# A change to a kernel

A Trainium2 kernel in Tile for eight cores. Each change is traced through the code before it is run; then its result is given, and at the end why.

## The inputs

From the reference program:

~~~python
kernel_name = 'mk_conv_preact_d2_conv_nchw32_r4_3a4aba'
~~~

The reference program's inputs, by name, type and shape, before any split over the cores:

~~~text
x: bfloat16 [8, 32, 128, 128]
L0_conv_weight: bfloat16 [32, 32, 3, 3]
L0_conv_bias: bfloat16 [32]
L1_conv_weight1: bfloat16 [32, 32, 36]
L1_conv_weight2: bfloat16 [32, 32, 36]
~~~

## The kernel

This version passes the check below. Lines that stand in the diff are not repeated here, as marked.

~~~python
from contextlib import ExitStack
import numpy as np
from concourse import mybir
import concourse.bass as bass
from concourse.libnrt import PhysicalAddress, get_dma_mask_from_physical, logical_to_physical_core_id
A = mybir.AluOpType
AF = mybir.ActivationFunctionType
X = mybir.AxisListType.X
BF = mybir.dt.bfloat16
F32 = mybir.dt.float32
F16 = mybir.dt.float16
EPS = 1e-5
TAPS = [
    ((1, 1), [(0, 1.0)]),
    ((1, 2), [(15, 0.0317460335791111), (22, 0.9682539701461792)]),
    ((1, 0), [(18, 0.01587301678955555), (19, 0.01587301678955555), (25, 0.4841269850730896), (26, 0.4841269850730896)]),
    ((2, 1), [(16, 0.007936508394777775), (17, 0.02380952425301075), (23, 0.2420634925365448), (24, 0.726190447807312)]),
    ((0, 1), [(20, 0.02380952425301075), (21, 0.007936508394777775), (27, 0.726190447807312), (28, 0.2420634925365448)]),
]
def input_shard_spec():
    return {}
# ... lines 22 to 72 stand in the diff
        S.activation(warm[:], epsb[:], AF.Sqrt)
        ones = T([128, 128], F32, "ones")
# ... lines 75 to 112 stand in the diff
        sw1 = T([32, 1], F32, "sw1")
# ... lines 114 to 120 stand in the diff
        isw = T([128, 1], F32, "isw")
        V.reciprocal(out=isw[:], in_=swb[:])
# ... lines 123 to 220 stand in the diff
        nm = T([128, 2], F32, "nm")
        V.tensor_tensor(out=va[:], in0=mx[:, :, 0], in1=mean, op=A.subtract)
# ... lines 223 to 235 stand in the diff
        V.tensor_scalar(out=qa[:], in0=r1[:], scalar1=isx[:], scalar2=127.0, op0=A.mult, op1=A.mult)
        qb = T([128, 2], F32, "qb")
        for s in range(2):
            V.scalar_tensor_tensor(out=qb[:, s:s + 1], in0=nm[:, s:s + 1], scalar=qa[:, s:s + 1], in1=c1536[:], op0=A.mult, op1=A.add)
        qah = T([128, 2, 2], F32, "qah")
        qbh = T([128, 2, 2], F32, "qbh")
        for e in range(2):
# ... lines 243 to 382 stand in the diff
                dphys = logical_to_physical_core_id(base, arm.node_id_4, trn_type="TRN2")
                pa = PhysicalAddress.from_phys(dphys)
                mask = get_dma_mask_from_physical(arm.pa.phys, dphys)
                if r == 0:
                    store(ob[s][:], 0)
# ... lines 388 to 409 stand in the diff
~~~

## The check

Each version is built for the chip and then run in the instruction-level simulator with its race detector on. The run must end, and the outputs must be finite and agree with the reference within bounds. A version can fail by a data race, a semaphore race, a deadlock, NaN or inf, wrong values, a read of memory that it has not written, or a refusal by the build. The simulator fills memory that was never written with NaN and refuses most reads of bytes that still belong to an earlier tile. Tile gives a tile its slot at its first write; tiles of one tag take their slots in the order in which the code first writes them, while other ready work may be reordered; a deadlock over slots is found when the kernel is built. The race detector takes semaphore waits and drains, with what follows from them, as order. Queue order serves between TensorE's matmuls and transposes, except in the row-tile case below; on another engine it does not order a compute instruction's write after an earlier compute instruction's read, whatever the distance. It also counts as data races, when nothing orders them, two engines on one PSUM bank and 32-partition quadrant, reads included; two matmuls from different row tiles of one tiling mode into one bank and quadrant; and two Pool instructions in which different Q7 cores both read or both write the same 16 partitions, the cores being counted from each operand's start partition. A wait on an engine's compute instruction covers its earlier compute instructions. Most reads of SBUF or PSUM bytes last written under another tensor's name are refused, padding included.

## Change 1, to the kernel above

~~~diff
--- before.py
+++ after.py
@@ -22,51 +22,57 @@
 def _consts():
     k = np.arange(128)
     mg1 = (k[:, None] // 2 == k[None] // 2) / 16.0
-    mg2 = ((k[:, None] % 64) // 2 == (k[None] % 64) // 2) / 32.0
-    mi2 = (k[:, None] % 64 == k[None] % 64) / 16.0
+    mg2 = ((k[:, None] % 32) // 2 == (k[None] % 32) // 2) / 64.0
+    mi2 = (k[:, None] % 32 == k[None] % 32) / 32.0
     return np.concatenate([mg1, mg2, mi2], 1).astype(np.float32)
 def kernel(tc, ins, outs):
     nc = tc.nc
     x, w0, b0, w1, w2 = (ins[k] for k in ("x", "L0_conv_weight", "L0_conv_bias", "L1_conv_weight1", "L1_conv_weight2"))
     o = outs[0]
     V, S, G, PE = nc.vector, nc.scalar, nc.gpsimd, nc.tensor
-    pid = nc.partition_id()
-    prev = (pid + 7) % 8
-    nxt = (pid + 1) % 8
+    ET = mybir.EngineType
     cn = nc.inline_tensor(_consts())
     with ExitStack() as es:
         sb = es.enter_context(tc.sbuf_pool(name="sb", bufs=1))
         tp = es.enter_context(tc.sbuf_pool(name="tp", bufs=2))
-        pc = es.enter_context(tc.tile_pool(name="pc", bufs=3, space=bass.MemoryType.PSUM))
-        pm = es.enter_context(tc.tile_pool(name="pm", bufs=2, space=bass.MemoryType.PSUM))
+        t4 = es.enter_context(tc.sbuf_pool(name="t4", bufs=4))
+        pc = es.enter_context(tc.tile_pool(name="pc", bufs=8, space=bass.MemoryType.PSUM))
         def T(shape, dt, name):
             return sb.tile(shape, dt, name=name)
-        def small():
-            return pm.tile([128, 512], F32, name="pm")
+        def bank():
+            return pc.tile([128, 512], F32, name="pc")
+        pid = nc.sync.partition_id()
+        prev = (pid + 7) % 8
+        nxt = (pid + 1) % 8
+        es.enter_context(tc.manual_schedule(engines={ET.PE, ET.DVE, ET.Activation, ET.Pool, ET.SP}))
         wn0 = T([32, 32, 9], BF, "wn0")
         wn = T([64, 32, 36], BF, "wn")
         bn = T([32, 1], BF, "bn")
         cst = T([128, 384], F32, "cst")
         S.dma_start(out=wn0[:], in_=w0.rearrange("o i a b -> o i (a b)"))
+        S.dma_start(out=bn[:], in_=b0.rearrange("(o u) -> o u", u=1))
         S.dma_start(out=cst[:], in_=cn[:, :])
-        S.dma_start(out=wn[0:32], in_=w1[:, :, :])
-        S.dma_start(out=wn[32:64], in_=w2[:, :, :])
-        S.dma_start(out=bn[:], in_=b0.rearrange("(o u) -> o u", u=1))
         mg1, mg2, mi2 = (cst[:, 128 * i:128 * i + 128] for i in range(3))
         xq = [T([128, 22, 128], BF, f"xq{s}") for s in range(2)]
-        xr = [T([128, 2, 12, 128], BF, f"xr{s}") for s in range(2)]
+        xr = [T([128, 4, 8, 128], BF, f"xr{s}") for s in range(2)]
         xvs = [x[4 * s:4 * s + 4].rearrange("b c h w -> (b c) h w") for s in range(2)]
+        xps = [x[4 * s:4 * s + 4].rearrange("b c h w -> c b h w") for s in range(2)]
         for s in range(2):
             nc.sync.dma_start(out=xq[s][:, 3:19, :], in_=xvs[s][:, bass.ds(pid * 16, 16), :])
         for s in range(2):
             nc.sync.dma_start(out=xq[s][:, 0:3, :], in_=xvs[s][:, bass.ds(prev * 16 + 13, 3), :])
             nc.sync.dma_start(out=xq[s][:, 19:22, :], in_=xvs[s][:, bass.ds(nxt * 16, 3), :])
-        for s in range(2):
-            xp = x[4 * s:4 * s + 4].rearrange("(rp i) c h w -> (i c) rp h w", i=2)
-            nc.sync.dma_start(out=xr[s][0:64, :, 2:12, :], in_=xp[:, :, bass.ds(pid * 16, 10), :])
-            nc.sync.dma_start(out=xr[s][64:128, :, 0:10, :], in_=xp[:, :, bass.ds(pid * 16 + 6, 10), :])
-            nc.sync.dma_start(out=xr[s][0:64, :, 0:2, :], in_=xp[:, :, bass.ds(prev * 16 + 14, 2), :])
-            nc.sync.dma_start(out=xr[s][64:128, :, 10:12, :], in_=xp[:, :, bass.ds(nxt * 16, 2), :])
+            if s == 0:
+                nc.sync.dma_start(out=wn[0:32], in_=w1[:, :, :])
+                nc.sync.dma_start(out=wn[32:64], in_=w2[:, :, :])
+        for s in range(2):
+            d, xp = xr[s], xps[s]
+            nc.sync.dma_start(out=d[0:32, :, 2:8, :], in_=xp[:, :, bass.ds(pid * 16, 6), :])
+            nc.sync.dma_start(out=d[32:64], in_=xp[:, :, bass.ds(pid * 16 + 2, 8), :])
+            nc.sync.dma_start(out=d[64:96], in_=xp[:, :, bass.ds(pid * 16 + 6, 8), :])
+            nc.sync.dma_start(out=d[96:128, :, 0:6, :], in_=xp[:, :, bass.ds(pid * 16 + 10, 6), :])
+            nc.sync.dma_start(out=d[0:32, :, 0:2, :], in_=xp[:, :, bass.ds(prev * 16 + 14, 2), :])
+            nc.sync.dma_start(out=d[96:128, :, 6:8, :], in_=xp[:, :, bass.ds(nxt * 16, 2), :])
         epsb = T([128, 1], F32, "epsb")
         G.memset(epsb[:], EPS)
         warm = T([128, 1], F32, "warm")
@@ -75,38 +81,21 @@
         G.memset(ones[:], 1.0)
         ident = T([128, 128], F32, "ident")
         G.affine_select(out=ident[:], in_=ones[:], pattern=[[-1, 128]], base=0, channel_multiplier=1, compare_op=A.is_equal, fill=0.0)
-        eb = T([64, 128], BF, "eb")
-        G.memset(eb[:], 0.0)
-        ef = T([64, 128], F16, "ef")
-        G.memset(ef[:], 0.0)
-        for g in range(2):
-            idg = ident[32 * g:32 * g + 32, 32 * g:32 * g + 32]
-            for c in (0, 96):
-                G.tensor_copy(eb[32 * g:32 * g + 32, c:c + 32], idg)
-                if g == 0:
-                    G.tensor_copy(ef[0:32, c:c + 32], idg)
+        idb = T([128, 128], BF, "idb")
+        G.tensor_copy(idb[:], ident[:])
+        idh = T([32, 32], F16, "idh")
+        G.tensor_copy(idh[:], ident[0:32, 0:32])
         sel = T([32, 4, 32], F32, "sel")
-        for g in range(4):
-            G.tensor_copy(sel[:, g, :], ident[0:32, 0:32])
-        mtab = T([128, 2, 8], F32, "mtab")
-        G.memset(mtab[:], 1.0)
-        G.memset(mtab[:, 0, 0:1], 0.0)
-        G.memset(mtab[:, 1, 7:8], 0.0)
-        mk = T([128, 2], F32, "mk")
-        G.tensor_copy(mk[:], mtab[:, :, bass.ds(pid, 1)].rearrange("p a u -> p (a u)"))
-        cmk = T([128, 2], F32, "cmk")
-        G.tensor_scalar(out=cmk[:], in0=mk[:], scalar1=-1.0, scalar2=1.0, op0=A.mult, op1=A.add)
-        cmq = T([128, 2], F32, "cmq")
-        G.tensor_scalar(out=cmq[:], in0=cmk[:], scalar1=0.0, scalar2=1536.0, op0=A.mult, op1=A.add)
+        G.tensor_copy(sel[:], ident[0:32, 0:32].unsqueeze(1).to_broadcast([32, 4, 32]))
         c1536 = T([128, 1], F32, "c1536")
         G.memset(c1536[:], 1536.0)
-        zero = T([128, 48], F32, "zero")
+        zero = T([128, 64], F32, "zero")
         G.memset(zero[:], 0.0)
         Q = [T([128, 22, 130], F16, f"q{s}") for s in range(2)]
-        Y = [T([128, 2, 12, 130], BF, f"y{s}") for s in range(2)]
+        Y = [T([128, 4, 8, 130], BF, f"y{s}") for s in range(2)]
         C1 = [T([128, 18, 130], BF, f"c1_{s}") for s in range(2)]
         RL = [T([128, 18, 130], BF, f"rl{s}") for s in range(2)]
-        C2 = [T([128, 2, 8, 128], BF, f"c2_{s}") for s in range(2)]
+        C2 = [T([128, 4, 512], BF, f"c2_{s}") for s in range(2)]
         for s in range(2):
             G.memset(Q[s][:, :, 0:130:129], 1536.0)
             G.memset(RL[s][:, :, 0:130:129], 0.0)
@@ -114,7 +103,7 @@
         V.tensor_reduce(out=sw1[:], in_=wn0[:].rearrange("p a b -> p (a b)"), axis=X, op=A.max, apply_absolute_value=True)
         dsw = T([32, 32], F32, "dsw")
         V.tensor_scalar(out=dsw[:], in0=ident[0:32, 0:32], scalar1=sw1[:], scalar2=None, op0=A.mult)
-        psw = small()
+        psw = bank()
         PE.matmul(psw[:, 0:32], ones[0:32, :], dsw[:], start=True, stop=True)
         swb = T([128, 1], F32, "swb")
         V.reduce_max(out=swb[:], in_=psw[:, 0:32], axis=X)
@@ -123,98 +112,104 @@
         MAG = 12582912.0
         qf = T([32, 9, 32], F32, "qf")
         qn = T([32, 9, 32], F16, "qn")
-        G.tensor_scalar(out=isw[:], in0=isw[:], scalar1=127.0, scalar2=None, op0=A.mult)
-        G.tensor_scalar(out=qf[:], in0=wn0[:].rearrange("p i t -> p t i"), scalar1=isw[0:32, :], scalar2=MAG, op0=A.mult, op1=A.add)
-        G.tensor_scalar(out=qf[:], in0=qf[:], scalar1=-MAG, scalar2=None, op0=A.add)
-        V.tensor_scalar(out=qn[:], in0=qf[:], scalar1=127.0, scalar2=-127.0, op0=A.min, op1=A.max)
+        V.tensor_scalar(out=isw[:], in0=isw[:], scalar1=127.0, scalar2=None, op0=A.mult)
+        V.tensor_scalar(out=qf[:], in0=wn0[:].rearrange("p i t -> p t i"), scalar1=isw[0:32, :], scalar2=MAG, op0=A.mult, op1=A.add)
+        V.tensor_scalar(out=qf[:], in0=qf[:], scalar1=-MAG, scalar2=127.0, op0=A.add, op1=A.min)
+        G.tensor_scalar(out=qn[:], in0=qf[:], scalar1=-127.0, scalar2=None, op0=A.max)
+        pid_g = nc.gpsimd.partition_id()
+        mtab = T([128, 2, 8], F32, "mtab")
+        G.memset(mtab[:], 1.0)
+        G.memset(mtab[:, 0, 0:1], 0.0)
+        G.memset(mtab[:, 1, 7:8], 0.0)
+        mk = T([128, 2], F32, "mk")
+        G.tensor_copy(mk[:], mtab[:, :, bass.ds(pid_g, 1)].rearrange("p a u -> p (a u)"))
+        cmk = T([128, 2], F32, "cmk")
+        G.tensor_scalar(out=cmk[:], in0=mk[:], scalar1=-1.0, scalar2=1.0, op0=A.mult, op1=A.add)
+        st1 = T([128, 2, 4], F32, "st1")
+        own = [xq[s][:, 3:19, :].rearrange("p h w -> p (h w)") for s in range(2)]
+        for s in range(2):
+            f = [tp.tile([128, 1024], BF, name=f"fold{k}") for k in range(2)]
+            ops = (A.max, A.min)
+            for k in range(2):
+                V.tensor_tensor(out=f[k][:], in0=own[s][:, 0:1024], in1=own[s][:, 1024:2048], op=ops[k])
+            n = 512
+            while n >= 128:
+                for k in range(2):
+                    V.tensor_tensor(out=f[k][:, 0:n], in0=f[k][:, 0:n], in1=f[k][:, n:2 * n], op=ops[k])
+                n //= 2
+            V.tensor_reduce(out=st1[:, s, 2:3], in_=f[0][:, 0:128], axis=X, op=A.max)
+            V.tensor_reduce(out=st1[:, s, 3:4], in_=f[1][:, 0:128], axis=X, op=A.min)
+        V.tensor_scalar(out=st1[:, :, 3], in0=st1[:, :, 3], scalar1=-1.0, scalar2=None, op0=A.mult)
+        WL0 = T([128, 9, 32], F16, "WL0")
+        WL = [T([128, 5, 32], BF, f"WLd{i}") for i in range(2)]
+        def spread(dst, src, row, e, taps):
+            p0 = bank()
+            for t in range(taps):
+                for g in range(4):
+                    PE.matmul(p0[32 * g:32 * g + 32, 32 * t:32 * t + 32], src[row:row + 32, t, :], e, start=True, stop=True)
+            S.activation(dst[:].rearrange("p t o -> p (t o)"), p0[:, 0:32 * taps], AF.Identity)
+        for s in range(2):
+            pf = bank()
+            for j in range(16):
+                PE.matmul(pf[:, 0:128], own[s][:, 128 * j:128 * j + 128], idb[:], start=j == 0, stop=j == 15)
+            jk = tp.tile([128, 2048], BF, name="jk")
+            S.activation(jk[:], own[s], AF.Square, scale=float(1.0 / np.sqrt(2048.0)), accum_out=st1[:, s, 1:2])
+            fs = tp.tile([128, 128], F32, name="fs")
+            S.activation(fs[:], pf[:, 0:128], AF.Identity, scale=1.0 / 2048)
+            pm1 = bank()
+            PE.matmul(pm1[:, 0:1], fs[:], ones[:, 0:1], start=True, stop=True)
+            S.activation(st1[:, s, 0:1], pm1[:, 0:1], AF.Identity)
+            if s == 0:
+                spread(WL0, qn, 0, idh[:], 9)
+        al1 = T([128, 8, 2, 4], F32, "al1")
+        alg = [T([128, 8, 4, 2], F32, f"alg{s}") for s in range(2)]
+        ali = [T([128, 8, 4, 6], F32, f"ali{s}") for s in range(2)]
+        alj = [T([128, 8, 4, 2], F32, f"alj{s}") for s in range(2)]
+        rb = [T([128, 8, 4, 512], BF, f"rb{s}") for s in range(2)]
+        ob = [T([128, 4, 512], BF, f"ob{s}") for s in range(2)]
+        bufs = [al1[:]] + [t[:] for l in (alg, ali, alj, rb) for t in l]
+        cc = es.enter_context(tc.collective(replica_groups=[list(range(8))], shared_outs=bufs, sems=21))
+        sem = list(cc.sems)
+        def exch(al, st, k):
+            cc.remote_dma_broadcast_einops(al, st, remote_sem=sem[k], repeat="R p f -> S p R f")
+            cc.wait_inc(sem[k], 16, acquire=[al])
+        def fl(ap):
+            return ap.rearrange("p r a b -> p r (a b)")
+        exch(fl(al1[:]), st1[:].rearrange("p s k -> p (s k)"), 0)
+        acc = T([64, 5, 32], F32, "acc")
+        kn = T([64, 5, 32], BF, "kn")
+        for n in range(4):
+            for t, (_, terms) in enumerate(TAPS):
+                if n < len(terms):
+                    k, c = terms[n]
+                    dst = kn[:, t, :] if n == len(terms) - 1 else acc[:, t, :]
+                    if n == 0:
+                        V.tensor_scalar(out=dst, in0=wn[:, :, k], scalar1=c, scalar2=None, op0=A.mult)
+                    else:
+                        V.scalar_tensor_tensor(out=dst, in0=wn[:, :, k], scalar=c, in1=acc[:, t, :], op0=A.mult, op1=A.add)
         bq = T([32, 2], F32, "bq")
         V.reduce_sum(out=bq[:, 1:2], in_=qn[:].rearrange("p t i -> p (t i)"), axis=X)
         G.tensor_scalar(out=bq[:, 1:2], in0=bq[:, 1:2], scalar1=-1536.0, scalar2=None, op0=A.mult)
         G.tensor_copy(bq[:, 0:1], bn[:])
-        pbq = small()
-        PE.matmul(pbq[:, 0:2], sel[:].rearrange("p g c -> p (g c)"), bq[:], start=True, stop=True)
-        bqs = T([128, 2], F32, "bqs")
-        S.activation(bqs[:], pbq[:, 0:2], AF.Identity)
-        WL0 = T([128, 9, 64], F16, "WL0")
-        def blockdiag(dst, src, row, e, taps):
-            p0 = pc.tile([128, 2, 512], F32, name="pc")
-            for t in range(taps):
-                for g in range(4):
-                    PE.matmul(p0[32 * g:32 * g + 32, t // 8, 64 * (t % 8):64 * (t % 8) + 64], src[row:row + 32, t, :], e[row:row + 32, 64 * (g % 2):64 * (g % 2) + 64], start=True, stop=True)
-            pf = p0[:].rearrange("p a b -> p (a b)")[:, 0:64 * taps]
-            S.activation(dst[:].rearrange("p t o -> p (t o)"), pf, AF.Identity)
-        blockdiag(WL0, qn, 0, ef, 9)
-        st1 = T([128, 2, 4], F32, "st1")
-        own = [xq[s][:, 3:19, :].rearrange("p h w -> p (h w)") for s in range(2)]
-        for s in range(2):
-            for op, k in ((A.max, 2), (A.min, 3)):
-                f = tp.tile([128, 1024], BF, name="fold")
-                V.tensor_tensor(out=f[:], in0=own[s][:, 0:1024], in1=own[s][:, 1024:2048], op=op)
-                n = 512
-                while n >= 128:
-                    V.tensor_tensor(out=f[:, 0:n], in0=f[:, 0:n], in1=f[:, n:2 * n], op=op)
-                    n //= 2
-                V.tensor_reduce(out=st1[:, s, k:k + 1], in_=f[:, 0:128], axis=X, op=op)
-            V.tensor_scalar(out=st1[:, s, 3:4], in0=st1[:, s, 3:4], scalar1=-1.0, scalar2=None, op0=A.mult)
-        def act_sum(s, fn, sc, k):
-            jk = tp.tile([128, 2048], BF, name="jk")
-            S.activation(jk[:], own[s], fn, scale=sc, accum_out=st1[:, s, k:k + 1])
-        act_sum(0, AF.Identity, 1.0 / 2048, 0)
-        act_sum(0, AF.Square, float(1.0 / np.sqrt(2048.0)), 1)
-        act_sum(1, AF.Square, float(1.0 / np.sqrt(2048.0)), 1)
-        f = T([128, 1024], F32, "gfold")
-        G.tensor_tensor(out=f[:], in0=own[1][:, 0:1024], in1=own[1][:, 1024:2048], op=A.add)
-        n = 512
-        while n >= 128:
-            G.tensor_tensor(out=f[:, 0:n], in0=f[:, 0:n], in1=f[:, n:2 * n], op=A.add)
-            n //= 2
-        V.reduce_sum(out=st1[:, 1, 0:1], in_=f[:, 0:128], axis=X)
-        V.tensor_scalar(out=st1[:, 1, 0:1], in0=st1[:, 1, 0:1], scalar1=1.0 / 2048, scalar2=None, op0=A.mult)
-        acc = T([64, 5, 32], F32, "acc")
-        kn = T([64, 5, 32], BF, "kn")
-        def disco():
-            for t, (_, terms) in enumerate(TAPS):
-                for n, (k, c) in enumerate(terms):
-                    last = n == len(terms) - 1
-                    dst = kn[:, t, :] if last else acc[:, t, :]
-                    if n == 0:
-                        V.tensor_scalar(out=dst, in0=wn[:, :, k], scalar1=c, scalar2=None, op0=A.mult)
-                    else:
-                        V.scalar_tensor_tensor(out=dst, in0=wn[:, :, k], scalar=c, in1=acc[:, t, :], op0=A.mult, op1=A.add)
-        WL = [T([128, 5, 64], BF, f"WL{i}") for i in range(2)]
-        al1 = T([128, 8, 2, 4], F32, "al1")
-        alg = [T([128, 8, 2, 2], F32, f"alg{s}") for s in range(2)]
-        ali = [T([128, 8, 4, 6], F32, f"ali{s}") for s in range(2)]
-        alj = [T([128, 8, 2, 2], F32, f"alj{s}") for s in range(2)]
-        rb = [T([128, 8, 2048], BF, f"rb{s}") for s in range(2)]
-        ob = [T([128, 2, 1024], BF, f"ob{s}") for s in range(2)]
-        bufs = [al1[:]] + [t[:] for l in (alg, ali, alj, rb) for t in l]
-        cc = es.enter_context(tc.collective(replica_groups=[list(range(8))], shared_outs=bufs, sems=23))
-        sem = list(cc.sems)
-        def exch(al, st, k):
-            cc.remote_dma_broadcast_einops(al, st, remote_sem=sem[k], repeat="R p f -> S p R f")
-            cc.wait_inc(sem[k], 16, acquire=[al])
-        exch(al1[:].rearrange("p r s k -> p r (s k)"), st1[:].rearrange("p s k -> p (s k)"), 0)
-        disco()
-        for i in range(2):
-            blockdiag(WL[i], kn, 32 * i, eb, 5)
         def moments(pref, mat, al):
-            k = al.shape[3]
-            pg = small()
-            PE.matmul(pg[:, 0:16 * k], mat, al.rearrange("p r s k -> p (r s k)"), start=True, stop=True)
-            mm = T([128, 2, 2], F32, pref + "mm")
-            V.tensor_reduce(out=mm[:], in_=pg[:, 0:16 * k].rearrange("p (r s k) -> p s k r", r=8, s=2)[:, :, 0:2, :], axis=X, op=A.add)
-            nv = T([128, 2], F32, pref + "nv")
-            for s in range(2):
-                V.scalar_tensor_tensor(out=nv[:, s:s + 1], in0=mm[:, s, 0:1], scalar=mm[:, s, 0:1], in1=mm[:, s, 1:2], op0=A.mult, op1=A.subtract)
-            sd = T([128, 2], F32, pref + "sd")
-            S.activation(sd[:], nv[:], AF.Sqrt, bias=epsb[:], scale=-1.0)
-            r = T([128, 2], F32, pref + "r")
+            n, k = al.shape[2], al.shape[3]
+            pg = bank()
+            PE.matmul(pg[:, 0:8 * n * k], mat, al.rearrange("p r s k -> p (r s k)"), start=True, stop=True)
+            mm = T([128, n, 2], F32, pref + "mm")
+            V.tensor_reduce(out=mm[:], in_=pg[:, 0:8 * n * k].rearrange("p (r s k) -> p s k r", r=8, s=n)[:, :, 0:2, :], axis=X, op=A.add)
+            nv = T([128, n], F32, pref + "nv")
+            V.tensor_tensor(out=nv[:], in0=mm[:, :, 0], in1=mm[:, :, 0], op=A.mult)
+            V.tensor_tensor(out=nv[:], in0=mm[:, :, 1], in1=nv[:], op=A.subtract)
+            sd = T([128, n], F32, pref + "sd")
+            S.activation(sd[:], nv[:], AF.Sqrt, bias=epsb[:])
+            return mm, sd
+        def recip(pref, sd, n):
+            r = T([128, n], F32, pref + "r")
             V.reciprocal(out=r[:], in_=sd[:])
-            return mm, r
+            return r
         mx = T([128, 2, 2], F32, "mx")
         V.tensor_reduce(out=mx[:], in_=al1[:, :, :, 2:4].rearrange("p r s k -> p s k r"), axis=X, op=A.max)
-        mm1, r1 = moments("g1", mg1, al1[:])
+        mm1, sd1 = moments("g1", mg1, al1[:])
         mean = mm1[:, :, 0]
         va = T([128, 2], F32, "va")
         vb = T([128, 2], F32, "vb")
@@ -223,13 +218,16 @@
         V.tensor_tensor(out=vb[:], in0=mx[:, :, 1], in1=mean, op=A.add)
         V.tensor_scalar(out=nm[:], in0=mean, scalar1=-1.0, scalar2=None, op0=A.mult)
         V.tensor_tensor(out=va[:], in0=va[:], in1=vb[:], op=A.max)
-        dg = T([128, 2, 128], F32, "dg")
-        for s in range(2):
-            V.tensor_scalar(out=dg[:, s, :], in0=ident[:], scalar1=va[:, s:s + 1], scalar2=r1[:, s:s + 1], op0=A.mult, op1=A.mult)
-        pd = small()
-        PE.matmul(pd[:, 0:256], ones[:], dg[:].rearrange("p s c -> p (s c)"), start=True, stop=True)
+        r1 = recip("g1", sd1, 2)
+        vm = T([128, 1], F32, "vm")
+        V.tensor_tensor(out=va[:], in0=va[:], in1=r1[:], op=A.mult)
+        V.tensor_tensor(out=vm[:], in0=va[:, 0:1], in1=va[:, 1:2], op=A.max)
+        dg = T([128, 128], F32, "dg")
+        V.tensor_scalar(out=dg[:], in0=ident[:], scalar1=vm[:], scalar2=None, op0=A.mult)
+        pd = bank()
+        PE.matmul(pd[:, 0:128], ones[:], dg[:], start=True, stop=True)
         sx = T([128, 1], F32, "sx")
-        V.reduce_max(out=sx[:], in_=pd[:, 0:256], axis=X)
+        V.reduce_max(out=sx[:], in_=pd[:, 0:128], axis=X)
         isx = T([128, 1], F32, "isx")
         V.reciprocal(out=isx[:], in_=sx[:])
         qa = T([128, 2], F32, "qa")
@@ -243,140 +241,175 @@
             G.tensor_scalar(out=qah[:, e, :], in0=qa[:], scalar1=mk[:, e:e + 1], scalar2=None, op0=A.mult)
             G.tensor_scalar(out=qbh[:, e, :], in0=qb[:], scalar1=-1536.0, scalar2=mk[:, e:e + 1], op0=A.add, op1=A.mult)
             G.tensor_scalar(out=qbh[:, e, :], in0=qbh[:, e, :], scalar1=1536.0, scalar2=None, op0=A.add)
+        pbq = bank()
+        PE.matmul(pbq[:, 0:2], sel[:].rearrange("p g c -> p (g c)"), bq[:], start=True, stop=True)
+        bqs = T([128, 2], F32, "bqs")
+        S.activation(bqs[:], pbq[:, 0:2], AF.Identity)
         sc = T([128, 1], F32, "sc")
         G.tensor_scalar(out=sc[:], in0=sx[:], scalar1=swb[:], scalar2=1.0 / 16129.0, op0=A.mult, op1=A.mult)
         bcor = T([128, 1], F32, "bcor")
         G.tensor_scalar(out=bcor[:], in0=bqs[:, 1:2], scalar1=sc[:], scalar2=bqs[:, 0:1], op0=A.mult, op1=A.add)
+        for i in range(2):
+            spread(WL[i], kn, 32 * i, idb[32 * i:32 * i + 32, 32 * i:32 * i + 32], 5)
         def quant(s):
             for lo, hi, a, b in ((3, 19, qa[:, s:s + 1], qb[:, s:s + 1]), (0, 3, qah[:, 0, s:s + 1], qbh[:, 0, s:s + 1]), (19, 22, qah[:, 1, s:s + 1], qbh[:, 1, s:s + 1])):
                 v = Q[s][:, lo:hi, 1:129]
                 V.tensor_scalar(out=v, in0=xq[s][:, lo:hi, :], scalar1=a, scalar2=b, op0=A.mult, op1=A.add)
                 V.tensor_scalar(out=v, in0=v, scalar1=1663.0, scalar2=1409.0, op0=A.min, op1=A.max)
-        stg = [T([128, 2, 2], F32, f"stg{s}") for s in range(2)]
-        bsg = [T([128, 2, 2, 6], F32, f"bsg{s}") for s in range(2)]
+        stg = [T([128, 4, 2], F32, f"stg{s}") for s in range(2)]
+        bsg = [T([128, 4, 6], F32, f"bsg{s}") for s in range(2)]
         def ex2(st, bs):
-            for rp in range(2):
-                V.bn_aggr(out=st[:, rp, :], in_=bs[:, rp].rearrange("p a b -> p (a b)"))
-            for rp in range(2):
-                V.scalar_tensor_tensor(out=st[:, rp, 1:2], in0=st[:, rp, 0:1], scalar=st[:, rp, 0:1], in1=st[:, rp, 1:2], op0=A.mult, op1=A.add)
-        def conv0(s, k):
-            ps = pc.tile([128, 2, 512], F32, name="pc")
-            for t in range(9):
-                dy, dx = t // 3, t % 3
-                for rp in range(2):
-                    for h in range(2):
-                        rows = slice(64 * rp, 64 * rp + 64)
-                        b = dy + 8 * h
-                        if k < 2:
-                            rhs = Q[s][rows, b + 2 + 4 * k:b + 6 + 4 * k, dx:dx + 128]
-                        else:
-                            rhs = Q[s][rows, b:b + 12, dx:dx + 128].rearrange("p (a two) w -> p a two w", two=2)[:, 0:6:5]
-                        PE.matmul(ps[64 * h:64 * h + 64, rp, :], WL0[rows, t, :], rhs, start=t == 0, stop=t == 8)
-            cv = tp.tile([128, 2, 4, 128], BF, name="cv")
-            S.activation(cv[:].rearrange("p r a w -> p r (a w)"), ps[:], AF.Identity, bias=bcor[:], scale=sc[:])
-            if k < 2:
-                r0 = 2 + 4 * k
-                for rp in range(2):
-                    V.tensor_tensor(out=Y[s][:, rp, r0:r0 + 4, 1:129], in0=xr[s][:, rp, r0:r0 + 4, :], in1=cv[:, rp], op=A.add)
-                for rp in range(2):
-                    V.bn_stats(out=bsg[s][:, rp, k, :], in_=Y[s][:, rp, r0:r0 + 4, 1:129])
-            else:
-                for e in range(2):
-                    V.tensor_tensor(out=Y[s][:, :, 10 * e:10 * e + 2, 1:129], in0=xr[s][:, :, 10 * e:10 * e + 2, :], in1=cv[:, :, 2 * e:2 * e + 2, :], op=A.add)
-            if k == 1:
-                ex2(stg[s], bsg[s])
-                exch(alg[s][:].rearrange("p r a b -> p r (a b)"), stg[s][:].rearrange("p a b -> p (a b)"), 1 + s)
-        W1s = [[T([128, 5, 64], BF, f"W1_{s}{rp}") for rp in range(2)] for s in range(2)]
+            for i in range(4):
+                V.bn_aggr(out=st[:, i, :], in_=bs[:, i, :])
+            sq = tp.tile([128, 4], F32, name="sq")
+            V.tensor_tensor(out=sq[:], in0=st[:, :, 0], in1=st[:, :, 0], op=A.mult)
+            V.tensor_tensor(out=st[:, :, 1], in0=st[:, :, 1], in1=sq[:], op=A.add)
+        def c0_mm(s, halo):
+            p = [bank() for _ in range(4)]
+            def taps(lo, hi):
+                for t in range(lo, hi):
+                    dy, dx = t // 3, t % 3
+                    for i in range(4):
+                        rows = slice(32 * i, 32 * i + 32)
+                        for q in range(4):
+                            b = 4 * q + dy
+                            if halo:
+                                rhs = Q[s][rows, b:b + 8, dx:dx + 128].rearrange("p (a two) w -> p a two w", two=2)[:, 0:4:3]
+                            else:
+                                rhs = Q[s][rows, b + 2:b + 6, dx:dx + 128]
+                            PE.matmul(p[i][32 * q:32 * q + 32, :], WL0[rows, t, :], rhs, start=t == 0, stop=t == 8)
+            return p, taps
+        def c0_evac(p):
+            cv = []
+            for i in range(4):
+                c = t4.tile([128, 4, 128], BF, name="cv")
+                S.activation(c[:].rearrange("p a w -> p (a w)"), p[i][:], AF.Identity, bias=bcor[:], scale=sc[:])
+                cv.append(c)
+            return cv
+        def c0_own(s, cv):
+            for i in range(4):
+                yo = Y[s][:, i, 2:6, 1:129]
+                V.tensor_tensor(out=yo, in0=xr[s][:, i, 2:6, :], in1=cv[i][:], op=A.add)
+                V.bn_stats(out=bsg[s][:, i, :], in_=yo)
+            ex2(stg[s], bsg[s])
+            exch(fl(alg[s][:]), stg[s][:].rearrange("p a b -> p (a b)"), 1 + s)
+        def c0_halo(s, cv):
+            for i in range(4):
+                V.tensor_tensor(out=Y[s][:, i].rearrange("p (a two) w -> p a two w", two=2)[:, 0:4:3, :, 1:129],
+                                in0=xr[s][:, i].rearrange("p (a two) w -> p a two w", two=2)[:, 0:4:3],
+                                in1=cv[i][:].rearrange("p (a two) w -> p a two w", two=2), op=A.add)
+            for e, row in ((0, 1), (1, 6)):
+                g = slice(0, 32) if e == 0 else slice(96, 128)
+                v = Y[s][g, :, row, 1:129]
+                V.tensor_scalar(out=v, in0=v, scalar1=mk[g, e:e + 1], scalar2=None, op0=A.mult)
+        W1s = [T([128, 4, 5, 32], BF, f"W1_{s}") for s in range(2)]
+        mob = [T([128, 4, 2], BF, f"mob{s}") for s in range(2)]
         def gn2(s):
-            mm, r = moments(f"g2{s}", mg2, alg[s][:])
-            for rp in range(2):
-                V.tensor_scalar(out=W1s[s][rp][:], in0=WL[0][:], scalar1=r[:, rp:rp + 1], scalar2=None, op0=A.mult)
-            mo = T([128, 2, 2], F32, f"mo{s}")
+            mm, sd = moments(f"g2{s}", mg2, alg[s][:])
+            G.tensor_tensor(out=Y[s][:, :, :, 0:130:129], in0=zero[:].rearrange("p (i a b) -> p i a b", i=4, b=2),
+                            in1=mm[:, :, 0:1].unsqueeze(3).to_broadcast([128, 4, 8, 2]), op=A.add)
             for e in range(2):
-                G.tensor_scalar(out=mo[:, e, :], in0=mm[:, :, 0], scalar1=cmk[:, e:e + 1], scalar2=None, op0=A.mult)
-            for rp in range(2):
-                for e, (lo, hi, row) in enumerate(((0, 64, 0), (64, 128, 10))):
-                    v = Y[s][lo:hi, rp, row:row + 2, 1:129]
-                    G.tensor_scalar(out=v, in0=v, scalar1=mk[lo:hi, e:e + 1], scalar2=mo[lo:hi, e, rp:rp + 1], op0=A.mult, op1=A.add)
-                G.tensor_scalar(out=Y[s][:, rp, :, 0:130:129], in0=zero[:, 0:24].rearrange("p (a b) -> p a b", b=2), scalar1=mm[:, rp, 0:1], scalar2=None, op0=A.add)
+                G.tensor_scalar(out=mob[s][:, :, e], in0=mm[:, :, 0], scalar1=cmk[:, e:e + 1], scalar2=None, op0=A.mult)
+            r = recip(f"g2{s}", sd, 4)
+            for i in range(4):
+                if i < 2:
+                    V.tensor_scalar(out=W1s[s][:, i], in0=WL[0][:], scalar1=r[:, i:i + 1], scalar2=None, op0=A.mult)
+                else:
+                    S.activation(W1s[s][:, i], WL[0][:], AF.Identity, scale=r[:, i:i + 1])
+        def c1_own(s):
+            p = [bank() for _ in range(4)]
+            for t, ((dy, dx), _) in enumerate(TAPS):
+                for q in range(4):
+                    rows = slice(32 * q, 32 * q + 32)
+                    for i in range(4):
+                        last = t == 4 and q in (1, 2)
+                        PE.matmul(p[q][32 * i:32 * i + 32, :], W1s[s][rows, i, t, :], Y[s][rows, i, 1 + dy:5 + dy, dx:dx + 128], start=t == 0, stop=last)
+            for i in range(4):
+                for q, t, e, c in ((0, 4, 0, 0), (3, 3, 1, 384)):
+                    rows = slice(32 * q, 32 * q + 32)
+                    PE.matmul(p[q][32 * i:32 * i + 32, c:c + 128], W1s[s][rows, i, t, :], mob[s][rows, i, e:e + 1].to_broadcast([32, 128]), start=False, stop=True)
+            return p
         bsi = [T([128, 4, 6], F32, f"bsi{s}") for s in range(2)]
-        def conv1(s, k):
-            n = 4 if k < 2 else 1
-            ps = pc.tile([128, 2, 512], F32, name="pc")
+        def c1_post(s, p):
+            for q in range(4):
+                d = C1[s][:, 1 + 4 * q:5 + 4 * q, 1:129]
+                S.activation(d, p[q][:].rearrange("p (a w) -> p a w", w=128), AF.Identity)
+                V.bn_stats(out=bsi[s][:, q, :], in_=d)
+            exch(fl(ali[s][:]), bsi[s][:].rearrange("p a b -> p (a b)"), 3 + s)
+        def c1_halo(s):
+            p = [bank() for _ in range(2)]
             for t, ((dy, dx), _) in enumerate(TAPS):
-                for h in range(2):
-                    for rp in range(2):
-                        rows = slice(64 * h, 64 * h + 64)
-                        ctr = (2 + 4 * k) if k < 2 else (1 if h == 0 else 10)
-                        rhs = Y[s][rows, rp, ctr - 1 + dy:ctr - 1 + dy + n, dx:dx + 128]
-                        PE.matmul(ps[64 * rp:64 * rp + 64, h, 0:128 * n], W1s[s][rp][rows, t, :], rhs, start=t == 0, stop=t == 4)
-            if k < 2:
-                for h in range(2):
-                    S.activation(C1[s][:, 1 + 8 * h + 4 * k:5 + 8 * h + 4 * k, 1:129], ps[:, h, :].rearrange("p (a w) -> p a w", w=128), AF.Identity)
-                    V.bn_stats(out=bsi[s][:, 2 * k + h, :], in_=ps[:, h, :])
-            else:
-                S.activation(C1[s][:, 0:18:17, 1:129], ps[:, :, 0:128], AF.Identity)
-            if k == 1:
-                exch(ali[s][:].rearrange("p r a b -> p r (a b)"), bsi[s][:].rearrange("p a b -> p (a b)"), 3 + s)
-        W2a = [T([128, 5, 64], BF, f"W2a{s}") for s in range(2)]
-        W2b = [T([128, 5, 64], BF, f"W2b{s}") for s in range(2)]
+                for e, q, b in ((0, 0, 0), (1, 3, 5)):
+                    rows = slice(32 * q, 32 * q + 32)
+                    for i in range(4):
+                        PE.matmul(p[e][32 * i:32 * i + 32, 0:128], W1s[s][rows, i, t, :], Y[s][rows, i, b + dy, dx:dx + 128], start=t == 0, stop=t == 4)
+            for e in range(2):
+                S.activation(C1[s][:, 17 * e, 1:129], p[e][:, 0:128], AF.Identity, scale=mk[:, e:e + 1])
+        W2a = [T([128, 5, 32], BF, f"W2a{s}") for s in range(2)]
+        W2b = [T([128, 5, 32], BF, f"W2b{s}") for s in range(2)]
+        moi = [T([128, 2], BF, f"moi{s}") for s in range(2)]
         def in1(s):
             mv = T([128, 2], F32, f"imv{s}")
             V.bn_aggr(out=mv[:], in_=ali[s][:].rearrange("p r a b -> p (r a b)"))
             m = mv[:, 0:1]
             sd = T([128, 1], F32, f"isd{s}")
             S.activation(sd[:], mv[:, 1:2], AF.Sqrt, bias=epsb[:])
+            G.tensor_scalar(out=C1[s][:, :, 0:130:129], in0=zero[:, 0:36].rearrange("p (a b) -> p a b", b=2), scalar1=m, scalar2=None, op0=A.add)
+            G.tensor_scalar(out=moi[s][:], in0=cmk[:], scalar1=m, scalar2=None, op0=A.mult)
+            nmk = T([128, 2], F32, f"nmk{s}")
+            G.tensor_scalar(out=nmk[:], in0=mk[:], scalar1=m, scalar2=-1.0, op0=A.mult, op1=A.mult)
+            V.tensor_scalar(out=RL[s][:, 1:17, 1:129], in0=C1[s][:, 1:17, 1:129], scalar1=m, scalar2=0.0, op0=A.subtract, op1=A.max)
             r = T([128, 1], F32, f"ir{s}")
             V.reciprocal(out=r[:], in_=sd[:])
-            mo = T([128, 2], F32, f"imo{s}")
-            G.tensor_scalar(out=mo[:], in0=cmk[:], scalar1=m, scalar2=None, op0=A.mult)
-            G.tensor_scalar(out=C1[s][:, :, 0:130:129], in0=zero[:, 0:36].rearrange("p (a b) -> p a b", b=2), scalar1=m, scalar2=None, op0=A.add)
-            for e in range(2):
-                row = C1[s][:, 17 * e, 1:129]
-                G.tensor_scalar(out=row, in0=row, scalar1=mk[:, e:e + 1], scalar2=mo[:, e:e + 1], op0=A.mult, op1=A.add)
             V.tensor_scalar(out=W2a[s][:], in0=WL[1][:], scalar1=r[:], scalar2=0.2, op0=A.mult, op1=A.mult)
             V.tensor_scalar(out=W2b[s][:], in0=WL[1][:], scalar1=r[:], scalar2=0.8, op0=A.mult, op1=A.mult)
-            V.tensor_scalar(out=RL[s][:, 1:17, 1:129], in0=C1[s][:, 1:17, 1:129], scalar1=m, scalar2=0.0, op0=A.subtract, op1=A.max)
-            V.tensor_scalar(out=RL[s][:, 0:18:17, 1:129], in0=C1[s][:, 0:18:17, 1:129], scalar1=m, scalar2=0.0, op0=A.subtract, op1=A.max)
-        stj = [T([128, 2, 2], F32, f"stj{s}") for s in range(2)]
-        bsj = [T([128, 2, 2, 6], F32, f"bsj{s}") for s in range(2)]
-        def conv2(s, k):
-            ps = pc.tile([128, 2, 512], F32, name="pc")
+            for e in range(2):
+                V.tensor_scalar(out=RL[s][:, 17 * e, 1:129], in0=C1[s][:, 17 * e, 1:129], scalar1=nmk[:, e:e + 1], scalar2=0.0, op0=A.add, op1=A.max)
+        stj = [T([128, 4, 2], F32, f"stj{s}") for s in range(2)]
+        bsj = [T([128, 4, 6], F32, f"bsj{s}") for s in range(2)]
+        def c2_mm(s):
+            p = [bank() for _ in range(4)]
             n = 0
             for src, w in ((C1[s], W2a[s]), (RL[s], W2b[s])):
                 for t, ((dy, dx), _) in enumerate(TAPS):
-                    for rp in range(2):
-                        for h in range(2):
-                            rows = slice(64 * rp, 64 * rp + 64)
-                            b = 8 * h + 4 * k + dy
-                            PE.matmul(ps[64 * h:64 * h + 64, rp, :], w[rows, t, :], src[rows, b:b + 4, dx:dx + 128], start=n == 0, stop=n == 9)
+                    for i in range(4):
+                        rows = slice(32 * i, 32 * i + 32)
+                        for q in range(4):
+                            PE.matmul(p[i][32 * q:32 * q + 32, :], w[rows, t, :], src[rows, 4 * q + dy:4 * q + dy + 4, dx:dx + 128], start=n == 0, stop=n == 9 and q in (1, 2))
                     n += 1
-            for rp in range(2):
-                S.activation(C2[s][:, rp, 4 * k:4 * k + 4, :].rearrange("p a w -> p (a w)"), ps[:, rp, :], AF.Identity)
-                V.bn_stats(out=bsj[s][:, rp, k, :], in_=ps[:, rp, :])
-            if k == 1:
-                ex2(stj[s], bsj[s])
-                exch(alj[s][:].rearrange("p r a b -> p r (a b)"), stj[s][:].rearrange("p a b -> p (a b)"), 5 + s)
+            for i in range(4):
+                rows = slice(32 * i, 32 * i + 32)
+                for q, t, e, c in ((0, 4, 0, 0), (3, 3, 1, 384)):
+                    PE.matmul(p[i][32 * q:32 * q + 32, c:c + 128], W2a[s][rows, t, :], moi[s][rows, e:e + 1].to_broadcast([32, 128]), start=False, stop=True)
+            return p
+        def c2_post(s, p):
+            for i in range(4):
+                S.activation(C2[s][:, i, :], p[i][:], AF.Identity)
+                V.bn_stats(out=bsj[s][:, i, :], in_=C2[s][:, i, :])
+            ex2(stj[s], bsj[s])
+            exch(fl(alj[s][:]), stj[s][:].rearrange("p a b -> p (a b)"), 5 + s)
         def in2(s):
-            mm, r = moments(f"i2{s}", mi2, alj[s][:])
-            m = mm[:, :, 0]
-            ab = T([128, 3, 2], F32, f"jab{s}")
+            mm, sd = moments(f"i2{s}", mi2, alj[s][:])
+            r = recip(f"i2{s}", sd, 4)
+            ab = T([128, 3, 4], F32, f"jab{s}")
             V.tensor_scalar(out=ab[:, 0, :], in0=r[:], scalar1=0.8, scalar2=None, op0=A.mult)
-            V.scalar_tensor_tensor(out=ab[:, 1, :], in0=m, scalar=-0.8, in1=r[:], op0=A.mult, op1=A.mult)
+            V.scalar_tensor_tensor(out=ab[:, 1, :], in0=mm[:, :, 0], scalar=-0.8, in1=r[:], op0=A.mult, op1=A.mult)
             V.tensor_scalar(out=ab[:, 2, :], in0=r[:], scalar1=0.2, scalar2=None, op0=A.mult)
-            for rp in range(2):
-                rl = tp.tile([128, 8, 128], BF, name="rl2")
-                S.activation(rl[:], C2[s][:, rp], AF.Relu, bias=ab[:, 1, rp:rp + 1], scale=ab[:, 0, rp:rp + 1])
-                c = C2[s][:, rp]
-                V.tensor_scalar(out=c, in0=c, scalar1=mm[:, rp, 0:1], scalar2=ab[:, 2, rp:rp + 1], op0=A.subtract, op1=A.mult)
-                V.tensor_tensor(out=c, in0=c, in1=Y[s][:, rp, 2:10, 1:129], op=A.add)
-                V.tensor_tensor(out=ob[s][:, rp, :].rearrange("p (a w) -> p a w", w=128), in0=c, in1=rl[:], op=A.add)
+            for i in range(4):
+                rl = t4.tile([128, 512], BF, name="rl2")
+                c = C2[s][:, i, :]
+                c2 = t4.tile([128, 512], BF, name="c2n")
+                S.activation(rl[:], c, AF.Relu, bias=ab[:, 1, i:i + 1], scale=ab[:, 0, i:i + 1])
+                V.tensor_scalar(out=c2[:], in0=c, scalar1=mm[:, i, 0:1], scalar2=ab[:, 2, i:i + 1], op0=A.subtract, op1=A.mult)
+                c2v = c2[:].rearrange("p (a w) -> p a w", w=128)
+                V.tensor_tensor(out=c2v, in0=c2v, in1=Y[s][:, i, 2:6, 1:129], op=A.add)
+                V.tensor_tensor(out=ob[s][:, i, :], in0=c2[:], in1=rl[:], op=A.add)
         def gather(s):
-            ov = o[4 * s:4 * s + 4].rearrange("(rp i) c (r h a) w -> h r (i c) rp (a w)", i=2, r=8, h=2)
+            ov = o[4 * s:4 * s + 4].rearrange("i c (r q a) w -> r q c i (a w)", r=8, q=4)
             def store(src, r):
-                for h in range(2):
-                    nc.sync.dma_start(out=ov[h, r], in_=src[64 * h:64 * h + 64])
-            for arm in tc.SwitchCoreId([mybir.EngineType.Pool, mybir.EngineType.SP]):
+                for q in range(4):
+                    nc.sync.dma_start(out=ov[r, q], in_=src[32 * q:32 * q + 32])
+            for arm in tc.SwitchCoreId([ET.Pool, ET.SP]):
                 lg = arm.logical
                 r = lg % 8
                 base = lg - r
@@ -388,22 +421,44 @@
                     for q in range(1, 8):
                         sp = logical_to_physical_core_id(base + q, arm.node_id_4, trn_type="TRN2")
                         tot = bin(get_dma_mask_from_physical(sp, dphys)).count("1")
-                        cc.wait_inc(sem[7 + 7 * s + q - 1], tot, acquire=[rb[s][:, q, :]])
-                        store(rb[s][:, q, :].rearrange("p (a b) -> p a b", a=2), q)
+                        cc.wait_inc(sem[7 + 7 * s + q - 1], tot, acquire=[rb[s][:, q]])
+                        store(rb[s][:, q], q)
                 else:
-                    cc.remote_dma(rb[s][:, r, :], ob[s][:].rearrange("p a b -> p (a b)"), remote_sem=sem[7 + 7 * s + r - 1], pid=pa.pnc, routing_id=pa.rid, dma_engine_mask=mask)
-        for s in range(2):
-            quant(s)
-            for k in range(3):
-                conv0(s, k)
-        for s in range(2):
-            gn2(s)
-            for k in range(3):
-                conv1(s, k)
-        for s in range(2):
-            in1(s)
-            for k in range(2):
-                conv2(s, k)
-        for s in range(2):
-            in2(s)
-            gather(s)
+                    cc.remote_dma(rb[s][:, r].rearrange("p a b -> p (a b)"), ob[s][:].rearrange("p a b -> p (a b)"), remote_sem=sem[7 + 7 * s + r - 1], pid=pa.pnc, routing_id=pa.rid, dma_engine_mask=mask)
+        quant(0)
+        pa_, ta = c0_mm(0, False)
+        ta(0, 9)
+        quant(1)
+        cva = c0_evac(pa_)
+        ph, th = c0_mm(0, True)
+        th(0, 9)
+        c0_own(0, cva)
+        cvh = c0_evac(ph)
+        pb_, tb = c0_mm(1, False)
+        tb(0, 9)
+        c0_halo(0, cvh)
+        cvb = c0_evac(pb_)
+        gn2(0)
+        pbh, tbh = c0_mm(1, True)
+        tbh(0, 5)
+        pa1 = c1_own(0)
+        tbh(5, 9)
+        c0_own(1, cvb)
+        c1_post(0, pa1)
+        c1_halo(0)
+        cvbh = c0_evac(pbh)
+        c0_halo(1, cvbh)
+        in1(0)
+        pa2 = c2_mm(0)
+        gn2(1)
+        pb1 = c1_own(1)
+        c2_post(0, pa2)
+        c1_post(1, pb1)
+        c1_halo(1)
+        in2(0)
+        in1(1)
+        pb2 = c2_mm(1)
+        c2_post(1, pb2)
+        in2(1)
+        gather(0)
+        gather(1)
~~~

### Trace

1. Hunks in the diff's order.
- `_consts`: `mg2` and `mi2` become modulo 32, with divisors 64 and 32.
- Setup: pool `t4` (bufs=4), one PSUM tag `pc` of [128,512] with bufs=8, `manual_schedule`, `pid` on sync only, and `xr` as [128,4,8,128].
- Constants: `idb`, `idh`, `zero` widened to 64, `Y` and `C2` reshaped.
- Weights and stats: quantization moves to DVE, sums go through PE (`pf`, `fs`, `pm1`), `spread` replaces `blockdiag`, sems=21.
- Scale: `vm`, and `dg` of 128 columns.
- Body: each convolution uses 32x32 matmuls; edges are corrected by `mob` and `moi`; stores use four row groups.
- Driver: an explicit interleaving, with both gathers at the end.

2. Layout of `xr`. Group q holds image rows 4q-2 to 4q+5. Group 1 loads from `pid * 16 + 2`, which is 4-2. Group 0 is 0:2 from prev plus 2:8 from own; group 3 is 0:6 from `pid * 16 + 10` plus 6:8 from next. All eight rows of every group are written. `Y` has rows 2:6 from `c0_own`, rows 0,1,6,7 from `c0_halo` (a=0 and a=3), and columns 0 and 129 from the Pool add. No unwritten byte remains.

3. Conv0 indices. `Q` index 3 is own row 0. For q=0, dy=0, the own read starts at 2, image row -1, correct. The halo takes b, b+1, b+6, b+7; at dy=1 these are images -2, -1, 4, 5, matching `Y` rows 0,1,6,7. For q=3, dy=2, b=14 and the range ends at 22, the extent of `Q`.

4. Do different row tiles meet in one bank and quadrant? `c0_mm` writes `p[i]` only from rows 32i. `c1_own` writes `p[q]` only from rows 32q. `c1_halo` has one q per bank. `c2_mm` writes `p[i]` from rows 32i. `spread` reads one `row` for its whole bank. Each bank sees one row tile per tile lifetime; reuse is separated by an evacuation that Tile waits for. This matters because the Trainium skill's PSUM page says writes from different row tiles of one tiling mode into one bank and quadrant collide. No case is left here.

5. Accumulation bits. In `c1_own`, bank p[0] quadrant i opens with `start=t == 0` over 512 columns; taps 1 to 4 add; the edge matmul with `start=False` adds in columns 0:128. Nothing else starts in that bank and quadrant meanwhile. For q=0 and q=3, stop is set only on the 128-column edge matmul. Does the missing stop on the other columns matter? The Trainium skill's PSUM page states that `last_mm` has no observable effect on hardware. `pf` starts at j=0 and adds through j=15. The single-shot columns of `spread` accumulate nothing.

6. Engines sharing a bank: `c1_post` reads PSUM on ScalarE alone and `bn_stats` reads `C1`; `c2_post` likewise reads `C2`. `pg` and `pd` go to DVE only, `pbq`, `pf` and `pm1` to ScalarE only. No Pool operand is in PSUM.

7. Slots of `pc`. pa_ takes 4 and ph 4. pb_ needs pa_ released, and `c0_evac(pa_)` stands before it. pg is released by its reduce. pbh (4) and pa1 (4) fill eight. `c1_halo(0)` then asks for two while pbh is evacuated only later on ScalarE. Is that a cycle? `c1_post(0, pa1)` comes first and frees four; Tile allocates from a free pool, so pbh's slots are not required. A strict rotation would demand pbh's slots and close a cycle, but that is not the stated allocator. Later pa2 plus pg is five, and pa2 plus pb1 is eight. `cv` has four slots: `c0_own(0, cva)` precedes `c0_evac(ph)`, `c0_halo(0, cvh)` precedes `c0_evac(pb_)`, and `c0_own(1, cvb)` precedes the last. Closed.

8. Engine order against exchanges. PE runs pg of `gn2(0)` after conv0 own of half 1; alg0 is sent in `c0_own(0)` earlier. For half 1, `c0_own(1)` sends before `gn2(1)`. `in1(0)` follows the send in `c1_post(0)`. Every core runs the same order up to gather, so each send precedes the need for its peers. Semaphores: 0, 1–2, 3–4, 5–6, then 7+7s+q-1, last 20; 21 are allotted.

9. Statistics. `mg2` sums 2 channels, 4 groups and 8 cores: 64. `mi2` sums 4 groups and 8 cores: 32. `mg1` stays 16. `pf[m,n]` sums own[n,128j+m] over j; `fs` divides by 2048 and `pm1` sums over m, the mean per channel. `moments` now takes E[x²] minus mean², so the positive Sqrt scale is right. `vm` is the maximum over both halves before the cross-partition broadcast; `pd` columns give each `vm`.

10. Edges. Core 0 has `mk[:,0]`=0. `Y` row 1 of group 0 becomes 0, and tap 4 (dy=0), columns 0:128, adds mean times weight. On core 7 tap 3 and column 384 serve row 3. `Y` row 0 stays unmasked, but feeds only `C1` row 0, scaled by `mk` to 0. In `in1`, `nmk`=0 gives RL=0, equal to relu(mean-mean); `moi` restores the mean for `W2a`. Values agree with the old replacement.

11. Operands and partitions. `spread` for i=1 pairs `kn` rows 32:64 with `idb[32:64,32:64]`, so both start at 32. `qn` and `idh` are both F16. DVE masks at `g`=96:128 use `mk[g]`, the same quadrant. Added Pool instructions all start at partition 0, so the core counts agree. The broadcast add has [128,4,8,2] on each side, and `zero` is 64 wide.

12. Space, bytes per partition: xq 11264, xr 16384, Q 11440, Y 16640, C1 and RL 18720, C2 8192, rb 65536, ob 8192, t4 12288, tp folds, jk and fs 17408; sum 186064. Smaller tiles add about 20600, giving about 206.7 thousand, against about 212,800. The margin is about 6 KiB.

13. Stores: `ov[r, q]` is [32,4,512], as are `src[32 * q:32 * q + 32]` and `rb[s][:, q]`. The order of c, i, (a w) matches partition 32q+c.

14. Nothing fails in the printed lines. The riskiest new access is `c1_halo(0)` taking two banks while pbh is open; `c1_post(0, pa1)` before it closes that. The unseen behaviour of `manual_schedule` with the collective remains the doubt. The forecast is a pass.

Verdict before the run: it passes the check (chance of passing: 71 in 100).

### Result

The version passed the check.

## Why change 1 passed

A near version deadlocked:

~~~text
concourse.bass_interp.DeadlockException: Deadlock detected!
Tile WL0_227 (needed by I-425, InstActivation from kernel.py::150) is waiting for a slot of tag 'WL0' (without tag= or offset=, a tile's tag is its name) of pool 'sb' (bufs=1); all of that tag's slots are held by WL0_226.
Tile pc_638 (needed by I-648, InstMatmult from kernel.py::280) is waiting for a slot of tag 'pc' (without tag= or offset=, a tile's tag is its name) of pool 'pc' (bufs=8); all of that tag's slots are held by pc_404, pc_426, pc_474, pc_475, pc_476, pc_477, pc_636, pc_637.
If the tiles on a line above must be live at the same time, raise bufs= for their tag or give some of them another tag.
[cut]
~~~

From that version to this one:

~~~diff
--- before.py
+++ after.py
@@ -142,5 +142,5 @@
         V.tensor_scalar(out=st1[:, :, 3], in0=st1[:, :, 3], scalar1=-1.0, scalar2=None, op0=A.mult)
         WL0 = T([128, 9, 32], F16, "WL0")
-        WL = [T([128, 5, 32], BF, f"WL{i}") for i in range(2)]
+        WL = [T([128, 5, 32], BF, f"WLd{i}") for i in range(2)]
         def spread(dst, src, row, e, taps):
             p0 = bank()
~~~

The easiest place to break was a tile name. With no `tag=` or `offset=`, a tile's tag is its name, as the message says, and pool `sb` has `bufs=1`. The conv0 weights are `T([128, 9, 32], F16, "WL0")`. In the near version `f"WL{i}"` named the conv1 weight tile `WL0` too, so both shared one slot.

The slot stays with the first tile until its last read, in `tbh(5, 9)`. But `spread(WL[i], kn, ...)` stands before `quant(0)` and all of conv0. Its `S.activation`, likely I-425, waited for that slot. Later ScalarE work, including each `c0_evac`, stands behind it, likely kept there by `manual_schedule`. No bank was then evacuated, so conv0 could not get `pc_638` with all eight `pc` slots held, and its reads of `WL0` could not finish. The second message line is thus a consequence: the `pc` tag is not short by itself.

`f"WLd{i}"` gives the conv1 and conv2 weights their own tags, and that one line separates the runs. The kernel before this change also had both `WL0` names. It had no `manual_schedule`, so ready work could be reordered and conv0 could run while the second tile waited; this is likely what protected it.

On a chip. No chip run of this version is shown, and a pass in the simulator leaves that open.

The trace in hindsight. The forecast was right, but the trace never reached the place where the near version broke. Step 7 came closest: it counted the slots of `pc` and `cv`, and the result settles its question about `c1_halo(0)`. It did not compare names in the one-slot pool `sb`, and step 1 does not list the rename to `f"WLd{i}"`. Two details are false. Step 13 gives `rb[s][:, q]` the shape [32,4,512], but it is [128,4,512], and only the slice that `store` takes from it has 32 partitions. Step 1 says that quantization moves to DVE, but the last clamp, which writes `qn`, moves from DVE to Pool. Neither detail affects the verdict. Step 14's open doubt about `manual_schedule` with the collective is settled for the simulator run. Step 12's 20600 is an estimate; the pass shows that the tiles fit.

To carry over. When a change fixes engine order over tiles whose tags are their names, expand every f-string name in a `bufs=1` pool, and check that no two tiles share a name where the later one's first write stands before the earlier one's last read.
